# A change to a kernel

A Trainium2 kernel in raw Bass. Each change is traced through the code before it is run; then its result is given, and at the end why.

## The inputs

From the reference program:

~~~python
kernel_name = 'mk_macaron_d1_jaxref_r4_9f8d67'
~~~

The reference program's inputs, by name, type and shape:

~~~text
L0_attn_x: float32 [1, 4096, 256]
L0_attn_Wq: float32 [256, 256]
L0_attn_bq: float32 [256]
L0_attn_Wk: float32 [256, 256]
L0_attn_bk: float32 [256]
L0_attn_Wv: float32 [256, 256]
L0_attn_bv: float32 [256]
L0_attn_Wo: float32 [256, 256]
L0_attn_bo: float32 [256]
L0_ffn_router_weight: float32 [256, 8]
L0_ffn_gate_up_proj: float32 [8, 256, 512]
L0_ffn_gate_up_proj_bias: float32 [8, 512]
L0_ffn_down_proj: float32 [8, 256, 256]
L0_ffn_down_proj_bias: float32 [8, 256]
~~~

## The kernel

This version passes the check below. Parts that the changes do not touch are left out, as marked.

~~~python
from contextlib import ExitStack
import concourse.bass as bass
from concourse import mybir
ALU = mybir.AluOpType
ACT = mybir.ActivationFunctionType
AX = mybir.AxisListType
F32 = mybir.dt.float32
F32R = mybir.dt.float32r
BF16 = mybir.dt.bfloat16
I32 = mybir.dt.int32
U32 = mybir.dt.uint32
P = 128
T, H = 4096, 256
NT = T // P
NG = NT // 2
KC = H // P
E, I = 8, 256
F = 2 * I
TOPK = 2
HEADS, HD = 16, 16
ROT = 5
NQ = TOPK * NT
NS = T * TOPK // P + E
NP = NS // 2
FULL = T * TOPK // P + E - 1
RING = 4
QC = 8
QK = QC // 2
NQC = NQ // QC
PAD = 16
LIMIT, ALPHA = 7.0, 1.702
EPS = 1e-5
GLU_LIMIT = 6.9999536
MASKED = -3.0e38
SKIP = 16384.0
C_ID, C_UP, C_BLK = 0, P, 2 * P
C_COS = 3 * P
C_SIN = C_COS + NT
C_P = C_SIN + NT * ROT
C_EPS = C_P + 2
C_E = C_EPS + 1
NCONST = C_E + E
NB = F + H
Q32, Q64 = 32, 64
WORK = 8192
def halves(s):
    return min(2, FULL - 2 * s) if isinstance(s, int) else 2
def wait(eng, sem, n):
    if not (isinstance(n, int) and n <= 0):
        eng.wait_ge(sem, n)
def repeat(eng, count, body):
    body(0)
    with eng.Fori(1, count) as it:
        body(it)
def stages(eng, step):
    for g in range(4):
        step(g, g, 0)
    with eng.Fori(1, NG // 4 - 1) as it:
        for j in range(4):
            step(it * 4 + j, j, it)
    for g in range(NG - 4, NG):
        step(g, g % 4, g // 4)
class Steps:
    def __init__(self, eng, sem, passed):
        self.eng, self.sem, self.passed, self.n, self.done_in_body = eng, sem, passed, 0, 0
    def hold(self):
        self.eng.sem_inc(self.passed, 1)
    def mark(self, ins):
        self.n = self.n + 1
        self.done_in_body += 1
        ins.then_inc(self.sem, 1)
        return self.n
    def need(self, n):
        self.eng.wait_ge(self.sem, n)
    def done(self, ins):
        self.need(self.mark(ins))
    def stages(self, per, step):
        for g in range(4):
            step(g, g, 0)
        base = self.n
        with self.eng.Fori(1, NG // 4 - 1) as it:
            self.n, self.done_in_body = base + (it - 1) * per, 0
            for j in range(4):
                step(it * 4 + j, j, it)
            assert self.done_in_body == per, self.done_in_body
        self.n = base + (NG // 4 - 2) * per
        for g in range(NG - 4, NG):
            step(g, g % 4, g // 4)
    def loop(self, count, per, body):
        base = self.n
        body(0)
        with self.eng.Fori(1, count) as it:
            self.n, self.done_in_body = base + it * per, 0
            body(it)
            assert self.done_in_body == per, self.done_in_body
        self.n = base + count * per
def build(nc, x, Wq, bq, Wk, bk, Wv, bv, Wo, bo, Wr, Wup, bup, Wdn, bdn, consts, out):
    ctx = ExitStack()
    def sb(name, shape, dt):
        return ctx.enter_context(nc.sbuf_tensor(name, shape, dt))
    def sem(name):
        return ctx.enter_context(nc.semaphore(name))
    def scratch(name, shape, dt=F32):
        return nc.dram_tensor(name, shape, dt).ap()
    with ctx:
# ... lines 106 to 120 left out
        cst = sb("cst", [P, NCONST], F32)
# ... lines 122 to 138 left out
        ps = ctx.enter_context(nc.psum_tensor("ps", [P, 8, 512], F32))
# ... lines 140 to 157 left out
        xn_f = [area(at, 2, H) for at in (0, 512, 2560, 7232)]
# ... lines 159 to 169 left out
        xn_a = area(2048, 4, 2, H)
        qk = area(4096, 2, 2, 2 * H)
        rotr = area(6144, 2, 2 * HEADS, ROT)
        roti = area(6464, 2, 2 * HEADS, ROT)
# ... lines 174 to 204 left out
            def __init__(self, n):
                s = self.s = lambda name: sem(f"{name}{n}")
                self.var, self.sd, self.norm_in, self.xn = s("var"), s("sd"), s("norm_in"), s("xn")
                self.x_T, self.x_hi, self.x_lo = s("x_T"), s("x_hi"), s("x_lo")
# ... lines 209 to 228 left out
        L = [Layer(0), Layer(1)]
        A = Norm(2)
        qk_ps, qk_sb, rot_parts, rot_done = sem("qk_ps"), sem("qk_sb"), sem("rot_parts"), sem("rot_done")
        xn_hi, xn_lo, rot_cos = sem("xn_hi"), sem("xn_lo"), sem("rot_cos")
# ... lines 233 to 243 left out
        def pair(v, g):
            return v[:, bass.ds(g * 2, 2)]
        def hot(b):
            at = 3136 + b * 1376
            return (area(at, QK, P, 2, dt=BF16), area(at + 512, QK, NS, 2, dt=BF16),
                    area(at + 800, 2, QK, NS * 2, dt=BF16).rearrange("p v k (j r) -> p v k j r", r=2))
        @block.sync
        def _(sp):
            sp.dma_start(cst[:, :], consts).then_inc(consts_loaded, 16)
            def load_x(c):
                sp.dma_start(xs[:, 8 * c:8 * c + 8, :], x_v[:, 8 * c:8 * c + 8, :]).then_inc(x_loaded[c], 16)
            load_x(0)
            load_x(1)
            def load_raw(e, b):
                sp.dma_start(raw[:, b, 0:KC * F].rearrange("p (c f) -> p c f", c=KC),
                             Wup[bass.ds(e, 1)].rearrange("a (c p) f -> p (a c) f", p=P)).then_inc(raw_loaded[b], 16)
                sp.dma_start(first_row[:, b, :], Wup[bass.ds(e, 1), 0:1, :].rearrange("a r f -> (a r) f").to_broadcast(
                    [P, F])).then_inc(raw_loaded[b], 16)
                sp.dma_start(up_bias[:, b, :], bup[bass.ds(e, 1)]).then_inc(raw_loaded[b], 16)
                sp.dma_start(raw[:, b, KC * F:KC * (F + H)].rearrange("p (c f) -> p c f", c=KC),
                             Wdn[bass.ds(e, 1)].rearrange("a (c p) f -> p (a c) f", p=P)).then_inc(raw_loaded[b], 16)
            load_raw(0, 0)
            def store_xn(g, j, it):
                static = isinstance(g, int)
                sp.wait_ge(L[0].xn, g + 1)
                sp.dma_start(pair(xn_v[0], g)[:, :, 0:H - 1], xn_f[j][:, :, 1:H]).then_inc(L[0].xn_stored[j], 16)
                if static and g == 0:
                    load_raw(1, 1)
# ... lines 272 to 285 left out
            def wait_scattered(n):
                for k in range(RING):
                    sp.wait_ge(L[n].scattered[k], 16 * sum(halves(s) for s in range(k, NP, RING)))
# ... lines 289 to 312 left out
            def finish(g, j, more):
                sp.wait_ge(L[1].y_used, g + 1)
                if more:
                    sp.dma_start(ybuf[:, j], pair(y_v[1], g + 4)).then_inc(L[1].y_loaded[j], 16)
                sp.dma_start(pair(out_v, g), pair(xs, g)).then_inc(out_stored, 16)
# ... lines 318 to 324 left out
        def _(pool):
            st = Steps(pool, pool_step, pool_passed)
            pool.dma_start(wr[:, :, :], Wr.rearrange("(c p) e -> p c e", p=P)).then_inc(router_loaded, 16)
            numbers_v = numbers[:, :].rearrange("p (n k) -> p n k", k=2)
            def make_iotas():
                for k, (dst, n, pattern, base) in enumerate((
                        (iotaS, P, [[1, P], [0, 2]], 0),
                        (iotaJ, NS, [[1, NS], [0, 2]], 0),
                        (numbers_v, NQ // 2, [[2, NQ // 2], [1, 2]], 1))):
                    st.done(nc.gpsimd.iota(iint[:, 0:n * 2], pattern=pattern, base=base, channel_multiplier=0))
                    st.done(nc.gpsimd.tensor_copy(dst[:, :, :], iint[:, 0:n * 2].rearrange("p (a b) -> p a b", b=2)))
            nc.gpsimd.memset(bstage, 0.0).then_inc(bias_zeroed, 1)
            make_iotas()
            pool.sem_inc(iotas_made, 1)
            def low(c, b, parts):
                pool.wait_ge(raw_hi, c + 1)
                for dst, src, hi in parts:
                    for a in range(KC):
                        for f in range(0, dst.shape[-1], H):
                            ins = nc.gpsimd.tensor_tensor(dst[:, a, f:f + H], src[:, a, f:f + H],
                                                          hi[:, a, f:f + H].bitcast(F32), ALU.subtract)
                ins.then_inc(raw_lo, 1)
            def body(it):
                for b in range(2):
                    e = it * 2 + b
                    w = [dn_w[h][:, :, bass.ds(e, 1), :].rearrange("p c a f -> p c (a f)") for h in range(2)]
                    low(e, b, [(w[1], raw[:, b, KC * F:KC * (F + H)].rearrange("p (c f) -> p c f", c=KC), w[0])])
# ... lines 352 to 354 left out
            def experts(n):
                l = L[n]
                for stored in l.xn_stored:
                    pool.wait_ge(stored, 16 * (NG // len(l.xn_stored)))
                pool.wait_ge(l.gates_stored, 16)
                pool.wait_ge(l.routed, 1)
                nc.gpsimd.memset(xg[:, :, :, 0:1], 1.0).then_inc(l.ones_in, 1)
                def gather(s):
                    k = s % RING
                    for u in range(halves(s)):
                        pool.indirect_dma_start(xg[:, k, u, 1:H + 1], None, xn_dram[n],
                                                bass.IndirectOffsetOnAxis(ap=gidx[:, 2 * s + u:2 * s + u + 1], axis=0)
                                                ).then_inc(l.gathered[k], 16)
                def scatter(s):
                    k = s % RING
                    pool.wait_ge(l.y_sb, s + 1)
                    for u in range(halves(s)):
                        pool.indirect_dma_start(y_dram[n],
                                                bass.IndirectOffsetOnAxis(ap=sidx[:, 2 * s + u:2 * s + u + 1], axis=0),
                                                ysb[:, k, u, :], None, bounds_check=T * TOPK - 1,
                                                oob_is_err=False).then_inc(l.scattered[k], 16)
                for s in range(RING):
                    gather(s)
                for s in range(NP):
                    if s + RING < NP:
                        pool.wait_ge(l.x_lo, s + 1)
                        gather(s + RING)
                    if s >= 2:
# ... lines 383 to 386 left out
            def first_pass(g, j, it):
                b = j % 2
                pool.wait_ge(xn_hi, g + 1)
                for u in range(2):
                    ins = nc.gpsimd.tensor_tensor(xn1[1][:, b, u, 0:H], xn_a[:, j, u],
                                                  xn1[0][:, b, u, 0:H].bitcast(F32), ALU.subtract)
                ins.then_inc(xn_lo, 1)
                v = qk[:, b].rearrange("p u (h j c) -> p u h j c", j=HD // 2, c=2)
                pool.wait_ge(rot_cos, g + 1)
                r, i = v[:, :, :, 0:ROT, 0], v[:, :, :, 0:ROT, 1]
                for u in range(2):
                    nc.gpsimd.tensor_tensor(r[:, u], r[:, u], rotr[:, u], ALU.subtract)
                for u in range(2):
                    ins = nc.gpsimd.tensor_tensor(i[:, u], i[:, u], roti[:, u], ALU.add)
                ins.then_inc(rot_done, 1)
                pool.wait_ge(k_hi, g + 1)
                for u in range(2):
                    ins = nc.gpsimd.tensor_tensor(aT[1][:, u].rearrange("p c k -> p (c k)"), qk[:, b, u, H:2 * H],
                                                  aT[0][:, u].rearrange("p c k -> p (c k)").bitcast(F32), ALU.subtract)
                ins.then_inc(k_lo, 1)
            stages(pool, first_pass)
            pool.wait_ge(mid_dve, 4)
            for b in range(2):
                pool.wait_ge(q_stored[b], 16 * (NG // 2))
            make_iotas()
            pool.sem_inc(iotas_made, 1)
            experts(1)
        @block.scalar
        def _(act):
            def high_up(e, b):
                act.wait_ge(folded, e + 1)
                into = raw[0:1, b, 0:F].rearrange("p (f c) -> p f c", c=2)
                rows = up_bias[:, b, :].rearrange("p (f c) -> p f c", c=2)
                nc.scalar.activation(into[:, :, 0], rows[:, :, 0], ACT.Copy)
                nc.scalar.activation(into[:, :, 1], rows[:, :, 1], ACT.Copy, bias=1.0).then_inc(bias_in, 1)
                act.wait_ge(bias_in, e + 1)
                nc.scalar.activation(up_w[0][:, :, bass.ds(e, 1), :].rearrange("p c a f -> p c (a f)"),
                                     raw[:, b, 0:KC * F].rearrange("p (c f) -> p c f", c=KC),
                                     ACT.Copy).then_inc(up_hi, 1)
            def high_down(e, b):
                nc.scalar.activation(dn_w[0][:, :, bass.ds(e, 1), :].rearrange("p c a f -> p c (a f)"),
                                     raw[:, b, KC * F:KC * (F + H)].rearrange("p (c f) -> p c f", c=KC),
                                     ACT.Copy).then_inc(raw_hi, 1)
            def sqrt_var(l, b, g):
                act.wait_ge(l.var, g + 1)
                nc.scalar.activation(small[:, 8 + 2 * b:10 + 2 * b],
                                     sbmv[:, 4 * b:4 * b + 4].rearrange("p (u c) -> p u c", c=2)[:, :, 1],
                                     ACT.Sqrt, bias=cst[:, C_EPS:C_EPS + 1]).then_inc(l.sd, 1)
            def normalise(g, j, stored):
                act.wait_ge(L[0].norm_in, g + 1)
                wait(act, L[0].xn_stored[j], 16 * stored)
                b = j % 2
                for u in range(2):
                    ins = nc.scalar.activation(xn_f[j][:, u, :],
                                               xs[:, bass.ds(g * 2 + u, 1), :].rearrange("p a h -> p (a h)"), ACT.Identity,
                                               bias=small[:, 2 * b + u:1 + 2 * b + u],
                                               scale=small[:, 12 + 2 * b + u:13 + 2 * b + u])
                ins.then_inc(L[0].xn, 1)
            def xn_out(l, n, g, b):
                act.wait_ge(l.xn_T, g + 1)
                if n == 1:
                    act.dma_start(pair(xn_v[n], g)[:, :, 0:H - 1], xn_r[:, b, :, 1:H]).then_inc(l.xn_stored[b], 16)
                nc.scalar.activation(xTf[:, b], ps[:, b, :].rearrange("p (u c t) -> p u c t", u=2, c=KC),
                                     ACT.Copy).then_inc(l.xn_Tsb, 1)
            def logits_out(l, g, b):
                act.wait_ge(l.logits, g + 1)
                nc.scalar.activation(pair(logit, g), ps[:, 6 + b, 0:2 * E].rearrange("p (u e) -> p u e", u=2),
                                     ACT.Copy).then_inc(l.logit_sb, 1)
            def norm_step(l, n, g, b, first=False, down=None):
                if n == 1 and not (isinstance(g, int) and g == NG - 1):
                    sqrt_var(l, 1 - b, g + 1)
                if down is not None:
                    down()
                xn_out(l, n, g, b)
                if not first:
                    logits_out(l, g - 1, 1 - b)
            sqrt_var(L[0], 0, 0)
            sqrt_var(L[0], 1, 1)
            normalise(0, 0, 0)
            act.wait_ge(bias_zeroed, 1)
            for q in (0, Q32, Q64):
                act.dma_start(bstage[q:q + E, F:NB], bdn).then_inc(bias_loaded, 16)
                for src, at in ((bq, 0), (bk, H), (bo, F)):
                    act.dma_start(bstage[q + E:q + E + 1, at:at + H],
                                  src.rearrange("(a o) -> a o", a=1)).then_inc(bias_loaded, 16)
            def first_norm(g, j, it):
                static = isinstance(g, int)
                down = None
                if not (static and g == NG - 1):
                    normalise(g + 1, (j + 1) % 4, it + (j == 3))
                if j % 2 == 0 and not (static and g == 0):
                    down = lambda: high_down(it * 2 + j // 2 - 1, 1 - j // 2)
                norm_step(L[0], 0, g, j % 2, first=static and g == 0, down=down)
                if not (static and g + 2 >= NG):
                    sqrt_var(L[0], j % 2, g + 2)
                if j % 2:
                    high_up(it * 2 + j // 2, j // 2)
            stages(act, first_norm)
            high_down(E - 1, 1)
# ... lines 486 to 489 left out
            def gates(n):
# ... lines 491 to 496 left out
                for ch in range(NQC):
# ... lines 498 to 500 left out
                    _, ht, values = hot(ch % 2)
                    nc.scalar.activation(values[:, 1], ht, ACT.Copy, scale=cst[:, C_P:C_P + 1]).then_inc(l.hot_hi, 1)
                    if ch == 1:
                        act.wait_ge(l.names_T, 1)
                        nc.scalar.activation(expert[:, :], ps[0:1, 5, 0:NS], ACT.Copy).then_inc(l.names, 1)
            def experts(l):
                def x_hi(s, b):
                    act.wait_ge(l.x_T, s + 1)
                    n = halves(s)
                    nc.scalar.activation(xT[0][:, b, 0:n],
                                         ps[:, b, :].rearrange("p (u c t) -> p u c t", u=2, c=KC)[:, 0:n], ACT.Copy).then_inc(l.x_hi, 1)
                def a_hi(s, b):
                    act.wait_ge(l.a_T, s + 1)
                    wait(act, l.y_ps, s - 1)
                    n = halves(s)
                    nc.scalar.activation(aTb[b][0][:, 0:n],
                                         ps[:, 6, :].rearrange("p (u c t) -> p u c t", u=2, c=KC)[:, 0:n], ACT.Copy).then_inc(l.a_hi, 1)
                def half_glu(s, b, u):
                    if u == 0:
                        wait(act, l.act, s - 1)
                    act.wait_ge(l.gu, s * 2 + u + 1)
                    nc.scalar.activation(glu[:, b, u, :],
                                         ps[:, 2 + 2 * b + u, :].rearrange("p (f c) -> p f c", c=2)[:, :, 0],
                                         ACT.Gelu_apprx_sigmoid).then_inc(l.glu, 1)
                def y_out(s, k, rounds):
                    act.wait_ge(l.y_ps, s + 1)
                    wait(act, l.scattered[k], 32 * rounds)
                    act.wait_ge(l.x_lo, s + 1)
                    for u in range(halves(s)):
                        ins = nc.scalar.activation(ysb[:, k, u, :], ps[:, 7, u * H:(u + 1) * H], ACT.Copy,
                                                   scale=slot_gate[:, k, u:u + 1])
                    ins.then_inc(l.y_sb, 1)
                def step(s, d, it):
                    b = (1 + d) % 2
                    if not (isinstance(s, int) and s + 1 >= NP):
                        x_hi(s + 1, 1 - b)
                    half_glu(s, b, 0)
                    a_hi(s - 1, 1 - b)
                    if halves(s) == 2:
                        half_glu(s, b, 1)
                    if not (isinstance(s, int) and s < 2):
                        y_out(s - 2, (d + 3) % RING, it - (d == 0))
                x_hi(0, 0)
                x_hi(1, 1)
                for u in range(2):
                    half_glu(0, 0, u)
                def body(it):
                    for d in range(RING):
                        step(it * RING + 1 + d, d, it)
                body(0)
                body(1)
                with act.Fori(2, (NP - 1) // RING) as it:
                    body(it)
                for s in range((NP - 1) // RING * RING + 1, NP):
                    step(s, (s - 1) % RING, (s - 1) // RING)
# ... lines 556 to 560 left out
            def xT_high(g, b):
                act.wait_ge(A.x_T, g + 1)
                nc.scalar.activation(xT[0][:, b], ps[:, b, :].rearrange("p (u c t) -> p u c t", u=2, c=KC),
                                     ACT.Copy).then_inc(A.x_hi, 1)
            def qk_out(g, b, k):
                wait(act, q_stored[b], 16 * k)
                wait(act, k_lo, g - 1)
                for u in range(2):
                    act.wait_ge(qk_ps, g * 2 + u + 1)
                    ins = nc.scalar.activation(qk[:, b, u, :], ps[:, 2 + 2 * b + u, :], ACT.Copy)
                ins.then_inc(qk_sb, 1)
            def xn_high(g, j):
                wait(act, g_used, g - 1)
                nc.scalar.activation(xn1[0][:, j % 2, :, 0:H], xn_a[:, j], ACT.Copy).then_inc(xn_hi, 1)
            def scale_cos(g, b):
                act.wait_ge(rot_parts, g + 1)
                for u in range(2):
                    w = qk[:, b, u, :].rearrange("p (h j c) -> p h j c", j=HD // 2, c=2)
                    ins = nc.scalar.activation(w[:, :, 0, :], w[:, :, 0, :], ACT.Copy,
                                               scale=cst[:, bass.ds(g * 2 + (C_COS + u), 1)])
                ins.then_inc(rot_cos, 1)
            def store_q(g, b):
                act.dma_start(pair(q_dram, g), qk[:, b, :, 0:H]).then_inc(q_stored[b], 16)
            def k_high(g, b):
                act.wait_ge(rot_done, g + 1)
                wait(act, g_used, g)
                nc.scalar.activation(aT[0].rearrange("p u c k -> p u (c k)"), qk[:, b, :, H:2 * H],
                                     ACT.Copy).then_inc(k_hi, 1)
            def first_pass(g, j, it):
                b, static = j % 2, isinstance(g, int)
                if not (static and g < 2):
                    xn_high(g - 2, (j + 2) % 4)
                    scale_cos(g - 2, b)
                if not (static and not 1 <= g <= NG):
                    qk_out(g - 1, 1 - b, it * 2 + (j - 1) // 2)
                if not (static and g >= NG):
                    xT_high(g, b)
                if not (static and g >= NG - 1):
                    sqrt_var(A, 1 - b, g + 1)
                if not (static and g < 2):
                    k_high(g - 2, b)
                    store_q(g - 2, b)
# ... lines 603 to 606 left out
            def q_high(g, b):
                act.wait_ge(q_T, g + 1)
                nc.scalar.activation(xT[0][:, b], ps[:, 2 + b, :].rearrange("p (u c t) -> p u c t", u=2, c=KC),
                                     ACT.Copy).then_inc(q_hi, 1)
# ... lines 611 to 617 left out
            def second_pass(g, j, it):
                b = j % 2
                static = isinstance(g, int)
                if not (static and g + 3 >= NG):
                    q_high(g + 3, 1 - b)
                norm_step(L[1], 1, g, b, first=static and g == 0)
# ... lines 624 to 628 left out
        def _(pe):
            def transpose4(bank, src, n=2):
                for u in range(n):
                    for c in range(KC):
                        k = (u * KC + c) * P
                        ins = nc.tensor.transpose(ps[:, bank, k:k + P], src[:, u, c * P:(c + 1) * P], ident)
                return ins
            def bias(out, e, lo, hi):
                nc.tensor.matmul(out, select[:, bass.ds(e, 1), :].rearrange("p a m -> p (a m)"), biases[:, lo:hi],
                                 start=True, stop=False)
            def product(out, st_hi, st_lo, mv_hi, mv_lo, stop, start=False):
                nc.tensor.matmul(out, st_hi, mv_hi, start=start, stop=False)
                nc.tensor.matmul(out, st_hi, mv_lo, start=False, stop=False)
                return nc.tensor.matmul(out, st_lo, mv_hi, start=False, stop=stop)
# ... lines 643 to 645 left out
            def xn_transpose(l, g, j):
                pe.wait_ge(l.xn, g + 1)
                transpose4(j % 2, xn_r[:, j % 2] if l is L[1] else xn_f[j]).then_inc(l.xn_T, 1)
            def logits(l, g, b):
                pe.wait_ge(l.xn_Tsb, g + 1)
                for u in range(2):
                    for c in range(KC):
                        ins = nc.tensor.matmul(ps[:, 6 + b, u * E:(u + 1) * E], xTf[:, b, u, c, :],
                                               wr[:, c, :], start=(c == 0), stop=(c == KC - 1))
                ins.then_inc(l.logits, 1)
            def layer_norm_loop(l):
                xn_transpose(l, 0, 0)
                def step(g, j, it):
                    if not (isinstance(g, int) and g == NG - 1):
                        xn_transpose(l, g + 1, (j + 1) % 4)
                    logits(l, g, j % 2)
                stages(pe, step)
# ... lines 663 to 682 left out
            def experts(l):
# ... lines 684 to 689 left out
                def load_names(s, k):
                    pe.load(names[k], expert[0:1, bass.ds(s * 2, 2)])
                def named(k):
                    return [pe.snap(r, min_val=0, max_val=E - 1) for r in names[k]]
                def x_transpose(s, b, k, rounds):
                    pe.wait_ge(l.gathered[k], 32 * rounds + 16 * halves(s))
                    transpose4(b, xg[:, k], halves(s)).then_inc(l.x_T, 1)
                def up(s, b, u, e):
                    if u == 0:
                        pe.wait_ge(l.x_lo, s + 1)
                    o = ps[:, 2 + 2 * b + u, :]
                    for c in range(KC):
                        ins = product(o, xT[0][:, b, u, c, :], xT[1][:, b, u, c, :], up_w[0][:, c, bass.ds(e, 1), :],
                                      up_w[1][:, c, bass.ds(e, 1), :], c == KC - 1, start=c == 0)
                    ins.then_inc(l.gu, 1)
                def a_transpose(s, b):
                    pe.wait_ge(l.act, s + 1)
                    wait(pe, l.a_lo, s)
                    transpose4(6, act_v[:, b], halves(s)).then_inc(l.a_T, 1)
                def down(s, b, e):
                    pe.wait_ge(l.a_lo, s + 1)
                    wait(pe, l.y_sb, s)
                    for u in range(halves(s)):
                        o = ps[:, 7, u * H:(u + 1) * H]
                        bias(o, e[u], F, NB)
                        for c in range(KC):
                            ins = product(o, aTb[b][0][:, u, c, :], aTb[b][1][:, u, c, :],
                                          dn_w[0][:, c, bass.ds(e[u], 1), :], dn_w[1][:, c, bass.ds(e[u], 1), :],
                                          c == KC - 1)
                    ins.then_inc(l.y_ps, 1)
                def step(s, d, it):
                    b, last = (1 + d) % 2, isinstance(s, int) and s + 1 >= NP
                    if not last:
                        x_transpose(s + 1, 1 - b, (d + 2) % RING, it + (d + 2) // RING)
                    e = named((d + 1) % RING)
                    up(s, b, 0, e[0])
                    if not last:
                        load_names(s + 1, (d + 2) % RING)
                    a_transpose(s - 1, 1 - b)
                    if halves(s) == 2:
                        up(s, b, 1, e[1])
                    if not (isinstance(s, int) and s < 2):
                        down(s - 2, b, named((d + 3) % RING))
                x_transpose(0, 0, 0, 0)
                x_transpose(1, 1, 1, 0)
                load_names(0, 0)
                load_names(1, 1)
                e = named(0)
                for u in range(2):
                    up(0, 0, u, e[u])
                def body(it):
                    for d in range(RING):
                        step(it * RING + 1 + d, d, it)
                repeat(pe, (NP - 1) // RING, body)
                for s in range((NP - 1) // RING * RING + 1, NP):
                    step(s, (s - 1) % RING, (s - 1) // RING)
                down(NP - 2, 0, named((NP - 2) % RING))
                a_transpose(NP - 1, 1)
                down(NP - 1, 1, named((NP - 1) % RING))
# ... lines 749 to 751 left out
            def a_in(g, j):
                pe.wait_ge(A.xn, g + 1)
                transpose4(j % 2, xn_a[:, j]).then_inc(A.x_T, 1)
            def project(g, b):
                for u in range(2):
                    o = ps[:, 2 + 2 * b + u, :]
                    if u == 0:
                        pe.wait_ge(A.x_lo, g + 1)
                    bias(o, E, 0, F)
                    for c in range(KC):
                        ins = product(o, xT[0][:, b, u, c, :], xT[1][:, b, u, c, :], qk_w[0][:, c, :], qk_w[1][:, c, :],
                                      c == KC - 1)
                    ins.then_inc(qk_ps, 1)
            def key_sums(g, b, first=False, last=False):
                pe.wait_ge(k_lo, g + 1)
                for u in range(2):
                    for a in range(KC):
                        o = ps[:, 6 + a, 0:H + 2]
                        hi, lo = aT[0][:, u, a, :], aT[1][:, u, a, :]
                        nc.tensor.matmul(o, hi, xn1[0][:, b, u, :], start=first and u == 0, stop=False,
                                         skip_group_check=True)
                        nc.tensor.matmul(o, hi, xn1[1][:, b, u, :], start=False, stop=False, skip_group_check=True)
                        ins = nc.tensor.matmul(o, lo, xn1[0][:, b, u, :], start=False, stop=last and u == 1,
                                               skip_group_check=True)
                ins.then_inc(g_used, 1)
            def first_pass(g, j, it):
                static = isinstance(g, int)
                if not (static and not 1 <= g <= NG):
                    project(g - 1, (j + 1) % 2)
                if not (static and g >= NG):
                    a_in(g, j)
                if not (static and g < 3):
                    key_sums(g - 3, (j + 1) % 2, first=static and g == 3, last=static and g == NG + 2)
# ... lines 785 to 787 left out
            def q_transpose(g, j, k):
                pe.wait_ge(q_loaded[j], 16 * (k + 1))
                transpose4(2 + j % 2, qin[:, j]).then_inc(q_T, 1)
# ... lines 791 to 814 left out
            def attend(g, b):
                for u in range(2):
                    o = ps[:, 4 + b, u * H:(u + 1) * H]
                    if u == 0:
                        wait(pe, x_done, g - 1)
                    bias(o, E, F, NB)
                    if u == 0:
                        pe.wait_ge(q_lo, g + 1)
                    for a in range(KC):
                        ins = product(o, xT[0][:, b, u, a, :], xT[1][:, b, u, a, :], qk_w[0][:, a, 0:H],
                                      qk_w[1][:, a, 0:H], a == KC - 1)
                ins.then_inc(o_ps, 1)
# ... lines 827 to 831 left out
            def second_pass(g, j, it):
                b, static = j % 2, isinstance(g, int)
                if not (static and g + 3 >= NG):
                    q_transpose(g + 3, (j + 3) % 4, it + (j + 3) // 4)
                if not (static and g + 2 >= NG):
                    attend(g + 2, b)
                xn_transpose(l, g, b)
                if not (static and g < 1):
                    logits(l, g - 1, 1 - b)
# ... lines 841 to 845 left out
        def _(dve):
# ... lines 847 to 849 left out
            v.memset(ones[:, :], 1.0)
            v.tensor_copy(upper[:, :], cst[:, C_UP:C_UP + P]).then_inc(consts_made, 1)
            rows = small[:, 16:17 + E]
            def make_select():
                st.done(v.tensor_tensor(rows, ident[:, 0:E + 1], ident[:, Q32:Q32 + E + 1], ALU.add))
                st.done(v.tensor_tensor(rows, rows, ident[:, Q64:Q64 + E + 1], ALU.add))
                st.done(v.tensor_copy(select[:, :, :], rows[:, :, None].to_broadcast([P, E + 1, P])))
            def split_biases():
                dve.wait_ge(bias_loaded, 16 * 12)
                st.done(v.tensor_copy(biases[:, :], bstage))
                st.done(v.tensor_tensor(bstage, bstage, biases[:, :], ALU.subtract))
                for q in (Q32, Q64):
                    st.done(v.tensor_copy(biases[q:q + 32, :], bstage[q:q + 32]))
                st.done(v.tensor_tensor(bstage[Q64:Q64 + 32], bstage[Q64:Q64 + 32], biases[Q64:Q64 + 32, :], ALU.subtract))
                v.tensor_copy(biases[Q64:Q64 + 32, :], bstage[Q64:Q64 + 32]).then_inc(bias_split, 1)
            def fold(e, b, k):
                dve.wait_ge(raw_loaded[b], 64 * (k + 1))
                w = raw[:, b, 0:KC * F].rearrange("p (c f) -> p c f", c=KC)
                v.tensor_tensor(w, w, first_row[:, b, None, :].to_broadcast([P, KC, F]), ALU.subtract).then_inc(folded, 1)
            def low_up(e, b):
                dve.wait_ge(up_hi, e + 1)
                w = [up_w[h][:, :, bass.ds(e, 1), :].rearrange("p c a f -> p c (a f)") for h in range(2)]
                v.tensor_tensor(w[1], raw[:, b, 0:KC * F].rearrange("p (c f) -> p c f", c=KC), w[0].bitcast(F32),
                                ALU.subtract).then_inc(up_lo, 1)
            mv = [[sbmv[:, 4 * b + 2 * u:4 * b + 2 * u + 2] for u in range(2)] for b in range(2)]
            def moment(b, c):
                return sbmv[:, 4 * b:4 * b + 4].rearrange("p (u c) -> p u c", c=2)[:, :, c]
            def moments(l, g, b):
                st.hold()
                for u in range(2):
                    ins = v.bn_stats(bst[:, b, u, :], xs[:, bass.ds(g * 2 + u, 1), :].rearrange("p a h -> p (a h)"))
                st.done(ins)
                st.hold()
                for u in range(2):
                    ins = v.bn_aggr(mv[b][u], bst[:, b, u, :])
                ins.then_inc(l.var, 1)
            def inverse(l, g, b):
                dve.wait_ge(l.sd, g + 1)
                return st.mark(v.reciprocal(small[:, 12 + 2 * b:14 + 2 * b], small[:, 8 + 2 * b:10 + 2 * b]))
            def normalise(l, dst, g, b, inverted):
                st.need(inverted)
                for u in range(2):
                    ins = v.tensor_scalar(dst[:, u, 0:H], xs[:, bass.ds(g * 2 + u, 1), :].rearrange("p a h -> p (a h)"),
                                          mv[b][u][:, 0:1], small[:, 12 + 2 * b + u:13 + 2 * b + u],
                                          ALU.subtract, ALU.mult)
                ins.then_inc(l.xn, 1)
            def scale_and_shift(l, g, b):
                wait(dve, l.xn, g - 1)
                st.need(inverse(l, g, b))
                v.scalar_tensor_tensor(out=small[:, 2 * b:2 + 2 * b], in0=moment(b, 0), scalar=-1.0,
                                       in1=small[:, 12 + 2 * b:14 + 2 * b], op0=ALU.mult,
                                       op1=ALU.mult).then_inc(l.norm_in, 1)
# ... lines 902 to 925 left out
            def route(n):
# ... lines 927 to 946 left out
                for k in range(TOPK):
# ... lines 948 to 953 left out
                    if k == 0:
                        st.done(v.scalar_tensor_tensor(out=lg, in0=oh[0], scalar=MASKED, in1=lg,
                                                       op0=ALU.mult, op1=ALU.add))
                v.tensor_tensor(small[:, 16:16 + NT], top[:, 1, :], top[:, 0, :], ALU.subtract).then_inc(l.gap, 1)
                if n == 0:
                    low_up(E - 1, 1)
                for stored in l.xn_stored:
                    dve.wait_ge(stored, 16 * (NG // len(l.xn_stored)))
                v.tensor_tensor(mask.rearrange("p (i e) -> p i e", e=E), oh[0], oh[1], ALU.add).then_inc(l.mask, 1)
                for k in range(2):
                    st.done(v.memset(scan[k][:, 0:PAD, :], 0.0))
# ... lines 965 to 993 left out
                st.done(v.tensor_scalar(name_col[:, 1:E], before[:, 1:E], 2.0, cst[:, C_P:C_P + 1], ALU.mult, ALU.is_le))
                v.tensor_reduce(name_col[:, 0:1], name_col[:, 1:E], AX.X, ALU.add).then_inc(l.name_col, 1)
                if n == 0:
                    dve.wait_ge(raw_lo, E + 1)
                for ch in range(NQC):
# ... lines 999 to 1001 left out
                    def column(src, n):
                        return src[:, ch * QC:(ch + 1) * QC].rearrange("p (k r) -> p k r", r=2)[:, :, None, :].to_broadcast(
                            [P, QK, n, 2])
# ... lines 1005 to 1007 left out
                    dve.wait_ge(l.hot_tile, ch + 1)
                    v.tensor_tensor(values[:, 0], column(numbers[:, :], NS), ht, ALU.mult).then_inc(l.hot, 1)
                dve.wait_ge(l.hot_used, NQC)
                st.done(v.tensor_copy(nam[:, 1, :], ps[:, 3, 0:NS]))
# ... lines 1012 to 1024 left out
            def experts(l):
                def x_lo(s, b, k):
                    dve.wait_ge(l.x_hi, s + 1)
                    n = halves(s)
                    for u in range(n):
                        v.scalar_tensor_tensor(out=slot_gate[:, k, u:u + 1], in0=xg[:, k, u, H:H + 1],
                                               scalar=sign[:, bass.ds(s * 2 + u, 1)],
                                               in1=second[:, bass.ds(s * 2 + u, 1)], op0=ALU.mult, op1=ALU.add)
                    v.tensor_tensor(xT[1][:, b, 0:n],
                                    ps[:, b, :].rearrange("p (u c t) -> p u c t", u=2, c=KC)[:, 0:n],
                                    xT[0][:, b, 0:n].bitcast(F32), ALU.subtract).then_inc(l.x_lo, 1)
                def a_lo(s, b):
                    dve.wait_ge(l.a_hi, s + 1)
                    n = halves(s)
                    v.tensor_tensor(aTb[b][1][:, 0:n],
                                    ps[:, 6, :].rearrange("p (u c t) -> p u c t", u=2, c=KC)[:, 0:n],
                                    aTb[b][0][:, 0:n].bitcast(F32), ALU.subtract).then_inc(l.a_lo, 1)
                def clip(s, b, u):
                    if u == 0:
                        wait(dve, l.act, s)
                    dve.wait_ge(l.glu, s * 2 + u + 1)
                    return v.tensor_scalar(upv[:, u, :],
                                           ps[:, 2 + 2 * b + u, :].rearrange("p (f c) -> p f c", c=2)[:, :, 1],
                                           1.0 - LIMIT, 1.0 + LIMIT, ALU.max, ALU.min)
                def activate(s, b, between=None):
                    n = halves(s)
                    ins = clip(s, b, 0)
                    if between is not None:
                        between()
                    if n == 2:
                        ins = clip(s, b, 1)
                    st.done(ins)
                    v.scalar_tensor_tensor(out=act_v[:, b, 0:n], in0=glu[:, b, 0:n], scalar=GLU_LIMIT,
                                           in1=upv[:, 0:n, :], op0=ALU.min, op1=ALU.mult).then_inc(l.act, 1)
                x_lo(0, 0, 0)
                x_lo(1, 1, 1)
                activate(0, 0)
                def step(s, d):
                    b = (1 + d) % 2
                    if not (isinstance(s, int) and s + 1 >= NP):
                        x_lo(s + 1, 1 - b, (d + 2) % RING)
                    activate(s, b, lambda: a_lo(s - 1, 1 - b))
                def body(it):
                    for d in range(RING):
                        step(it * RING + 1 + d, d)
                st.loop((NP - 1) // RING, RING, body)
                for s in range((NP - 1) // RING * RING + 1, NP):
                    step(s, (s - 1) % RING)
                a_lo(NP - 1, 1)
            def combine(l, g, j, k, between=None):
                dve.wait_ge(l.y_loaded[j], 16 * (k + 1))
                def add(c):
                    return v.tensor_tensor(pair(xs, g), pair(xs, g), ybuf[:, j, :, c, :], ALU.add)
                first = st.mark(add(0))
                if between is not None:
                    between()
                st.need(first)
                add(1).then_inc(l.y_used, 1)
            route(0)
            experts(L[0])
            def xT_low(g, b):
                dve.wait_ge(A.x_hi, g + 1)
                v.tensor_tensor(xT[1][:, b], ps[:, b, :].rearrange("p (u c t) -> p u c t", u=2, c=KC),
                                xT[0][:, b].bitcast(F32), ALU.subtract).then_inc(A.x_lo, 1)
            def rotate(g, b):
                dve.wait_ge(qk_sb, g + 1)
                wait(dve, rot_done, g)
                for u in range(2):
                    w = qk[:, b, u, :].rearrange("p (h j c) -> p h j c", j=HD // 2, c=2)
                    sin = cst[:, bass.ds(g * 2 * ROT + (C_SIN + u * ROT), ROT)][:, None, :].to_broadcast(
                        [P, 2 * HEADS, ROT])
                    v.tensor_tensor(rotr[:, u], w[:, :, 0:ROT, 1], sin, ALU.mult)
                    ins = v.tensor_tensor(roti[:, u], w[:, :, 0:ROT, 0], sin, ALU.mult)
                ins.then_inc(rot_parts, 1)
            def first_pass(g, j, it):
                b, static = j % 2, isinstance(g, int)
                inverted = inverse(A, g, b)
                def turn_and_normalise():
                    if not (static and g < 2):
                        rotate(g - 2, b)
                    normalise(A, xn_a[:, j], g, b, inverted)
                if not (static and g == NG - 1):
                    combine(L[0], g + 1, 1 - b, it * 2 + (j + 1) // 2, turn_and_normalise)
                else:
                    turn_and_normalise()
                if not (static and g == NG - 1):
                    dve.wait_ge(L[0].y_used, g + 2)
                    moments(A, g + 1, 1 - b)
                xT_low(g, b)
            combine(L[0], 0, 0, 0)
            dve.wait_ge(L[0].y_used, 1)
            v.memset(xn1[0][:, :, :, H:H + 1].bitcast(F32), 1.0)
            v.memset(xn1[0][:, :, :, H + 1:H + 2].bitcast(F32), 0.0)
            v.memset(xn1[1][:, :, :, H:H + 2].bitcast(F32), 0.0)
# ... lines 1119 to 1122 left out
            def q_low(g, b):
                dve.wait_ge(q_hi, g + 1)
                v.tensor_tensor(xT[1][:, b], ps[:, 2 + b, :].rearrange("p (u c t) -> p u c t", u=2, c=KC),
                                xT[0][:, b].bitcast(F32), ALU.subtract).then_inc(q_lo, 1)
            dve.wait_ge(g_used, NG)
            v.tensor_copy(gsb, ps[:, 6:8, 0:H + 2]).then_inc(mid_dve, 1)
# ... lines 1129 to 1133 left out
            v.tensor_tensor(sT, ps[:, 5, 0:KC * P].rearrange("p (a k) -> p a k", a=KC),
                            cst[:, None, C_BLK:C_BLK + P].to_broadcast([P, KC, P]), ALU.mult).then_inc(mid_dve, 1)
            q_low(1, 1)
            dve.wait_ge(m_hi, 1)
            v.tensor_tensor(qk_w[1][:, :, 0:H], ps[:, 4, :].rearrange("p (a o) -> p a o", a=KC),
                            qk_w[0][:, :, 0:H].bitcast(F32), ALU.subtract).then_inc(m_lo, 1)
            dve.wait_ge(m_lo, 1)
            v.engine_nop().then_inc(mid_dve, 1)
            l1 = L[1]
            def add_out(g, b):
                dve.wait_ge(o_ps, g + 1)
                xr = pair(xs, g)
                v.tensor_tensor(xr, xr, ps[:, 4 + b, :].rearrange("p (u h) -> p u h", u=2), ALU.add).then_inc(x_done, 1)
            def second_pass(g, j, it):
                b, static = j % 2, isinstance(g, int)
                k = it * 2 + j // 2
                inverted = inverse(l1, g, b)
                if not (static and g + 1 >= NG):
                    add_out(g + 1, 1 - b)
                wait(dve, l1.xn_stored[b], 16 * k)
                normalise(l1, xn_r[:, b], g, b, inverted)
                if not (static and g + 1 >= NG):
# ... lines 1156 to 1166 left out
            def last_body(it):
                for j in range(4):
                    combine(l1, it * 4 + j, j, it)
            st.loop(NG // 4, 4, last_body)
_INS = ["L0_attn_x", "L0_attn_Wq", "L0_attn_bq", "L0_attn_Wk", "L0_attn_bk", "L0_attn_Wv", "L0_attn_bv",
# ... lines 1172 to 1190 left out
def kernel(**inputs):
# ... lines 1192 to 1197 left out
    args = [nc.dram_tensor(name, a.shape, mybir.dt.from_np(a.dtype), kind="ExternalInput").ap()
            for name, a in arrays.items()]
    out = nc.dram_tensor("out", (1, T, H), F32, kind="ExternalOutput").ap()
# ... lines 1201 to 1204 left out
~~~

## The check

Each version is built for the chip and then run in the instruction-level simulator with its race detector on. The run must end, and the outputs must be finite and agree with the reference within bounds. A version can fail by a data race, a semaphore race, a deadlock, NaN or inf, wrong values, a read of memory that it has not written, or a refusal by the build. The simulator fills memory that was never written with NaN and refuses most reads of bytes that still belong to an earlier tile.

## Change 1, to the kernel above

~~~diff
--- before.py
+++ after.py
@@ -393,12 +393,10 @@
                 ins.then_inc(xn_lo, 1)
                 v = qk[:, b].rearrange("p u (h j c) -> p u h j c", j=HD // 2, c=2)
                 pool.wait_ge(rot_cos, g + 1)
+                pool.wait_ge(rot_parts, g + 1)
                 r, i = v[:, :, :, 0:ROT, 0], v[:, :, :, 0:ROT, 1]
-                for u in range(2):
-                    nc.gpsimd.tensor_tensor(r[:, u], r[:, u], rotr[:, u], ALU.subtract)
-                for u in range(2):
-                    ins = nc.gpsimd.tensor_tensor(i[:, u], i[:, u], roti[:, u], ALU.add)
-                ins.then_inc(rot_done, 1)
+                nc.gpsimd.tensor_tensor(r, r, rotr, ALU.subtract)
+                nc.gpsimd.tensor_tensor(i, i, roti, ALU.add).then_inc(rot_done, 1)
                 pool.wait_ge(k_hi, g + 1)
                 for u in range(2):
                     ins = nc.gpsimd.tensor_tensor(aT[1][:, u].rearrange("p c k -> p (c k)"), qk[:, b, u, H:2 * H],
@@ -432,16 +430,14 @@
                 nc.scalar.activation(small[:, 8 + 2 * b:10 + 2 * b],
                                      sbmv[:, 4 * b:4 * b + 4].rearrange("p (u c) -> p u c", c=2)[:, :, 1],
                                      ACT.Sqrt, bias=cst[:, C_EPS:C_EPS + 1]).then_inc(l.sd, 1)
-            def normalise(g, j, stored):
-                act.wait_ge(L[0].norm_in, g + 1)
-                wait(act, L[0].xn_stored[j], 16 * stored)
-                b = j % 2
+            def normalise(l, dst, g, b):
+                act.wait_ge(l.norm_in, g + 1)
                 for u in range(2):
-                    ins = nc.scalar.activation(xn_f[j][:, u, :],
+                    ins = nc.scalar.activation(dst[:, u, :],
                                                xs[:, bass.ds(g * 2 + u, 1), :].rearrange("p a h -> p (a h)"), ACT.Identity,
                                                bias=small[:, 2 * b + u:1 + 2 * b + u],
                                                scale=small[:, 12 + 2 * b + u:13 + 2 * b + u])
-                ins.then_inc(L[0].xn, 1)
+                ins.then_inc(l.xn, 1)
             def xn_out(l, n, g, b):
                 act.wait_ge(l.xn_T, g + 1)
                 if n == 1:
@@ -462,7 +458,7 @@
                     logits_out(l, g - 1, 1 - b)
             sqrt_var(L[0], 0, 0)
             sqrt_var(L[0], 1, 1)
-            normalise(0, 0, 0)
+            normalise(L[0], xn_f[0], 0, 0)
             act.wait_ge(bias_zeroed, 1)
             for q in (0, Q32, Q64):
                 act.dma_start(bstage[q:q + E, F:NB], bdn).then_inc(bias_loaded, 16)
@@ -473,7 +469,9 @@
                 static = isinstance(g, int)
                 down = None
                 if not (static and g == NG - 1):
-                    normalise(g + 1, (j + 1) % 4, it + (j == 3))
+                    k = (j + 1) % 4
+                    wait(act, L[0].xn_stored[k], 16 * (it + (j == 3)))
+                    normalise(L[0], xn_f[k], g + 1, k % 2)
                 if j % 2 == 0 and not (static and g == 0):
                     down = lambda: high_down(it * 2 + j // 2 - 1, 1 - j // 2)
                 norm_step(L[0], 0, g, j % 2, first=static and g == 0, down=down)
@@ -541,9 +539,9 @@
                     if not (isinstance(s, int) and s < 2):
                         y_out(s - 2, (d + 3) % RING, it - (d == 0))
                 x_hi(0, 0)
+                half_glu(0, 0, 0)
                 x_hi(1, 1)
-                for u in range(2):
-                    half_glu(0, 0, u)
+                half_glu(0, 0, 1)
                 def body(it):
                     for d in range(RING):
                         step(it * RING + 1 + d, d, it)
@@ -573,7 +571,7 @@
                 wait(act, g_used, g - 1)
                 nc.scalar.activation(xn1[0][:, j % 2, :, 0:H], xn_a[:, j], ACT.Copy).then_inc(xn_hi, 1)
             def scale_cos(g, b):
-                act.wait_ge(rot_parts, g + 1)
+                act.wait_ge(qk_sb, g + 1)
                 for u in range(2):
                     w = qk[:, b, u, :].rearrange("p (h j c) -> p h j c", j=HD // 2, c=2)
                     ins = nc.scalar.activation(w[:, :, 0, :], w[:, :, 0, :], ACT.Copy,
@@ -588,6 +586,9 @@
                                      ACT.Copy).then_inc(k_hi, 1)
             def first_pass(g, j, it):
                 b, static = j % 2, isinstance(g, int)
+                if not (static and g >= NG):
+                    wait(act, xn_lo, g - 3)
+                    normalise(A, xn_a[:, j], g, b)
                 if not (static and g < 2):
                     xn_high(g - 2, (j + 2) % 4)
                     scale_cos(g - 2, b)
@@ -730,13 +731,13 @@
                         up(s, b, 1, e[1])
                     if not (isinstance(s, int) and s < 2):
                         down(s - 2, b, named((d + 3) % RING))
-                x_transpose(0, 0, 0, 0)
-                x_transpose(1, 1, 1, 0)
                 load_names(0, 0)
                 load_names(1, 1)
+                x_transpose(0, 0, 0, 0)
                 e = named(0)
-                for u in range(2):
-                    up(0, 0, u, e[u])
+                up(0, 0, 0, e[0])
+                x_transpose(1, 1, 1, 0)
+                up(0, 0, 1, e[1])
                 def body(it):
                     for d in range(RING):
                         step(it * RING + 1 + d, d, it)
@@ -1057,8 +1058,7 @@
                     v.scalar_tensor_tensor(out=act_v[:, b, 0:n], in0=glu[:, b, 0:n], scalar=GLU_LIMIT,
                                            in1=upv[:, 0:n, :], op0=ALU.min, op1=ALU.mult).then_inc(l.act, 1)
                 x_lo(0, 0, 0)
-                x_lo(1, 1, 1)
-                activate(0, 0)
+                activate(0, 0, lambda: x_lo(1, 1, 1))
                 def step(s, d):
                     b = (1 + d) % 2
                     if not (isinstance(s, int) and s + 1 >= NP):
@@ -1087,26 +1087,23 @@
                 v.tensor_tensor(xT[1][:, b], ps[:, b, :].rearrange("p (u c t) -> p u c t", u=2, c=KC),
                                 xT[0][:, b].bitcast(F32), ALU.subtract).then_inc(A.x_lo, 1)
             def rotate(g, b):
-                dve.wait_ge(qk_sb, g + 1)
+                dve.wait_ge(qk_ps, g * 2 + 2)
                 wait(dve, rot_done, g)
-                for u in range(2):
-                    w = qk[:, b, u, :].rearrange("p (h j c) -> p h j c", j=HD // 2, c=2)
-                    sin = cst[:, bass.ds(g * 2 * ROT + (C_SIN + u * ROT), ROT)][:, None, :].to_broadcast(
-                        [P, 2 * HEADS, ROT])
-                    v.tensor_tensor(rotr[:, u], w[:, :, 0:ROT, 1], sin, ALU.mult)
-                    ins = v.tensor_tensor(roti[:, u], w[:, :, 0:ROT, 0], sin, ALU.mult)
-                ins.then_inc(rot_parts, 1)
+                w = ps[:, 2 + 2 * b:4 + 2 * b, :].rearrange("p u (h j c) -> p u h j c", j=HD // 2, c=2)
+                sin = cst[:, bass.ds(g * 2 * ROT + C_SIN, 2 * ROT)].rearrange("p (u j) -> p u j", u=2)[
+                    :, :, None, :].to_broadcast([P, 2, 2 * HEADS, ROT])
+                v.tensor_tensor(rotr, w[:, :, :, 0:ROT, 1], sin, ALU.mult)
+                v.tensor_tensor(roti, w[:, :, :, 0:ROT, 0], sin, ALU.mult).then_inc(rot_parts, 1)
             def first_pass(g, j, it):
                 b, static = j % 2, isinstance(g, int)
-                inverted = inverse(A, g, b)
-                def turn_and_normalise():
+                scale_and_shift(A, g, b)
+                def turn():
                     if not (static and g < 2):
                         rotate(g - 2, b)
-                    normalise(A, xn_a[:, j], g, b, inverted)
                 if not (static and g == NG - 1):
-                    combine(L[0], g + 1, 1 - b, it * 2 + (j + 1) // 2, turn_and_normalise)
+                    combine(L[0], g + 1, 1 - b, it * 2 + (j + 1) // 2, turn)
                 else:
-                    turn_and_normalise()
+                    turn()
                 if not (static and g == NG - 1):
                     dve.wait_ge(L[0].y_used, g + 2)
                     moments(A, g + 1, 1 - b)
~~~

### Trace

1. The hunks in order.
 - Pool `first_pass`: adds a wait on `rot_parts`. The per-`u` subtract and add on `qk[:, b]` with `rotr`/`roti` become one instruction each.
 - ACT `normalise`: now takes layer and destination. The `xn_stored` wait moves to the caller in `first_norm`.
 - ACT experts prologue: order becomes `x_hi(0)`, `half_glu(0,0,0)`, `x_hi(1)`, `half_glu(0,0,1)`.
 - ACT `scale_cos`: waits on `qk_sb`, not `rot_parts`.
 - ACT `first_pass`: adds `wait(act, xn_lo, g - 3)` and `normalise(A, xn_a[:, j], g, b)`.
 - PE experts prologue: `load_names` first, `x_transpose(1, ...)` after `up(0, 0, 0, e[0])`.
 - DVE experts prologue: `x_lo(1, 1, 1)` goes between the two clips.
 - DVE `rotate`: reads PSUM banks 2+2b and 3+2b, waits on `qk_ps`, one instruction per product.
 - DVE `first_pass`: `scale_and_shift(A, g, b)` replaces inverse plus normalise.

2. Layer 0 norm. Old g=1 call: `normalise(1, 1, 0)`, parity 1, no stored wait. New: k=1, wait count 0, `xn_f[1]`, parity 1. At j=3, it=1 (g=7): k=0, count 16*2, the same as before. Only the order of two waits in a row differs, and both must pass before the write. This closes equal.

3. Experts prologue, run by hand. PE loads names, transposes slot 0 to bank 0 (`x_T`=1). ACT `x_hi(0)` gives `x_hi`=1, DVE `x_lo(0)` gives `x_lo`=1. PE `up(0,0,0)` waits for `x_lo` 1 and gives `gu`=1, then writes bank 1 (`x_T`=2) and goes on to bank 3 (`gu`=2). ACT: `gu` 1, `x_T` 2, `gu` 2, in the order PE makes them. DVE: clip 0 needs `glu` 1, `x_lo(1)` needs `x_hi` 2, clip 1 needs `glu` 2. No cycle. PE's next write of bank 0 is `x_transpose(2, ...)`, after its wait for `x_lo` 1, so both readers of bank 0 are finished. The start of PE `experts` is partly left out; its waits stand ahead of both old and new calls.

4. Does `A` have `norm_in`? The printed initialiser creates `var, sd, norm_in, xn` together, and `A` already uses three of these. The class head is left out. Only DVE `scale_and_shift` would increment `A.norm_in`, and only ACT would increment `A.xn`, so each wait has one source.

5. Step counts on DVE. The old body marked `inverse`, one `combine` and one `moments`; `scale_and_shift` marks only `inverse`. The sum per body is unchanged, so the assertion in `stages` holds as before.

6. Reuse of `small`. At g=6, b=0, `inverse` writes columns 12:14, which ACT `normalise(A, ..., 4, 0)` reads. `wait(dve, l.xn, g - 1)` waits for 5, the completion of group 4. The same wait covers columns 0:2. `st.need(inverse(...))` covers the read of the reciprocal by the next DVE instruction. The sd columns are read by `inverse(4)`, waited for, before the moments whose `var` lets ACT overwrite them. The mean is read on DVE before a later `bn_aggr` rewrites it; DVE waits for `inverse(5)` in between, behind it in the strict FIFO. This is sound.

7. Reuse of `xn_a[:, j]`. At g=4, slot 0 held group 0. Readers: PE `a_in(0)`, ACT `xn_high(0)`, Pool's subtract. ACT waits for `xn_lo` 1, which Pool gives after its subtract, itself after `xn_hi` 1. ACT `xT_high(0)` waited for `x_T` 1, hence for PE. At g=3 the count is 0 and slot 3 is fresh. At g=NG-1=15 the count is 12, group 11, slot 3. The first writes also follow DVE's `norm_in`, which follows `y_loaded[0]`; the `area` map is partly left out, and no newly exposed overlap shows in print.

8. `xs`: ACT reads pair g after `norm_in`, behind DVE's `wait_ge(L[0].y_used, g + 2)` of the trip before. The later overwrite is `add_out`, behind `o_ps` from PE, which had waited for `A.xn`. Ordered.

9. Can the new wait on `norm_in` close a cycle? ACT trip 6 needs DVE trip 6 to start, hence DVE trip 5 to end: `A.x_hi` 6 from ACT trip 5, and `rotate(3)` with `qk_ps` 8 (PE trip 4) and `rot_done` 3. The latter is Pool group 2, fed by `rot_cos` of ACT trip 4 and `rot_parts` of DVE trip 4. All are earlier trips. Pool's `xn_lo` 3 needs `xn_hi` 3, ACT trip 4, and `k_hi` 2, ACT trip 3. ACT's `k_high(4)` in trip 6 needs `rot_parts` 5 from DVE trip 6, which needs no later ACT item. No cycle.

10. Operands of `rotate`. `w` is [128, 2, 32, 8, 2], sliced to [128, 2, 32, 5] with steps 512, 16, 2. `sin` has steps 5, 0, 1 over 2, 32, 5; columns `g*10 + u*5 + j` match the old ones. One PSUM tensor input and one SBUF input are legal on VectorE (the Trainium skill, PSUM page: at most one). Three free dimensions already occur with `column`. On Pool everything is in SBUF and `qk` steps 512 over u. All legal.

11. Values. `rotate` formerly read `qk` before the cosine scaling; now it reads the unscaled PSUM. ACT scales after its own `qk_sb`, and Pool waits for `rot_cos` and `rot_parts`. The products are the same. `rotr` is reused after `rot_done` g.

12. PE overwrite of the banks DVE reads: `project(6)` writes 2 and 3 after `x_lo` 7, from `xT_low` in DVE trip 6, behind `rotate(4)` in DVE's FIFO. Closed. At the end `key_sums(15)` waits for `k_lo` 16, which follows `rot_parts` 16, before PE's middle part.

13. Do ACT and DVE read one bank at once? The Trainium skill's PSUM page says two engines' reads of one bank and quadrant collide. `qk_out(4)` runs in ACT trip 5, before `sqrt_var(A, ..., 6)`. DVE's `rotate(4)` in trip 6 follows `inverse`, which waits for `sd` 7. Ordered. For `rotate(14)`, `xT_low(15)` waits for `x_hi` 16, after `qk_out(14)`. For `rotate(15)`, after trip 15, the printed waits are `qk_ps` 32 and `rot_done` 15. The latter leads to `scale_cos(14)`, which ACT issues before `qk_out(15)`. So the printed waits leave two reads of banks 4 and 5 unordered. They are reads only, so no value is overwritten; a bank conflict would need them to overlap. The call of `rotate(15)` and what stands around it are left out. Pool's two passes of 320 elements for group 14 delay DVE while ACT copies, which makes the overlap narrow but not excluded.

14. Weighing. Counts, slots, shapes and values all close. The riskiest new access is DVE's PSUM read in `rotate`; in the loop it is closed by `dve.wait_ge(l.sd, g + 1)` and against PE by `pe.wait_ge(A.x_lo, g + 1)`. The last group's read beside ACT's read is the one open place, possible rather than certain. The forecast is a pass, with a bank conflict at that tail as the main alternative.

Verdict before the run: it passes the check (chance of passing: 62 in 100).

### Result

The version failed with a data race.

~~~text
PsumBankConflict: PSUM bank conflict (core 0): DVE READ(ps) and the earlier Activation READ(ps) both use PSUM bank 4, partitions 0-31, and nothing orders them: the earlier instruction is Activation instruction #518 and engine DVE is only synchronized with Activation instructions through #517.
Prior Instruction I-2682 : ACT Activation wait:S[qk_ps]>=31 out=[dt.float32@work_set+5120:[[8192, 128], [1, 512]]] in=[dt.float32@ps_set+2048:[[4096, 128], [1, 512]], 0, 1, 0] func=ActivationFunctionType.Copy 
Current Instruction I-8522 : DVE TensorTensor wait:S[rot_done]>=15 out=[dt.float32@work_set+6144:[[8192, 128], [1, 320]]] in=[dt.float32@ps_set+2049:[[4096, 128], [16, 64], [2, 5]], dt.float32@cst_set+566:[[587, 128], [5, 2], [0, 32], [1, 5]]] op=AluOpType.mult 
  Fi
~~~

## Trying a fix

Step 13 found this fault: ACT #518, waiting for `qk_ps` 31, is `qk_out(15)` at `u` 0, and the DVE read waiting for `rot_done` 15 is `rotate(15)`. ACT is known only through #517. The message is cut after "Fi". Waiting on `qk_sb` orders DVE behind both copies.

~~~diff
--- before.py
+++ after.py
@@ -1088,5 +1088,5 @@
                                 xT[0][:, b].bitcast(F32), ALU.subtract).then_inc(A.x_lo, 1)
             def rotate(g, b):
-                dve.wait_ge(qk_ps, g * 2 + 2)
+                dve.wait_ge(qk_sb, g + 1)
                 wait(dve, rot_done, g)
                 w = ps[:, 2 + 2 * b:4 + 2 * b, :].rearrange("p u (h j c) -> p u h j c", j=HD // 2, c=2)
~~~

`qk_sb` g + 1 comes from the second copy of `qk_out(g)`, and ACT had waited for both `qk_ps` counts, so PE's writes stay ordered too. `qk_out(15)` needs `k_lo` 14, hence `rot_parts` 14, never `rotate(15)`: no cycle. In the loop `sd` already orders the same copies. No step count or space changes. The remaining risk is a later fault that the early stop hid, perhaps in left-out lines; a pass is likely. Chance of passing: 88 in 100.

The patched version passed the check.

The run confirms that the wait on `qk_sb` removes the conflict and that no later fault was hidden in what it ran; the patched version was not run on a chip. The patch cures the fault. It gives up the overlap of the last group's products with ACT's copies, while `rotate` still reads PSUM and `scale_cos` still need not wait for it.

## Why change 1 failed

The deciding rule is the Trainium skill's PSUM page: two engines on one bank and quadrant at once collide, a ScalarE read with a VectorE read included. Before the change `rotate` read `qk` in SBUF, so DVE did not touch these banks there. On a chip an overlap raises `PSUM_COLLISION`, and the readers mostly get wrong data; whether these two overlap in time there is not run.

The trace in hindsight. Step 13 reached the exact pair and then softened it: "They are reads only, so no value is overwritten", with an overlap "narrow but not excluded". Step 14 forecast a pass on that.

Neither excuse holds. The page cited in that step lists read against read as a collision after which the readers mostly get wrong data, and the check asks for an order, not for an overlap in time.

The narrowness was never computed either. In the failing version the second copy of `qk_out(15)`, of bank 5, waits for `qk_ps` 32, one of the two counts that release `rotate(15)`. No printed wait keeps DVE off either bank while ACT still copies it.

Step 12's order against PE holds, and so does step 13's cover for groups 4 and 14.

To carry over. When one engine's read moves from an SBUF copy to the PSUM bank that another engine copied it from, find a wait that orders it, before or after, against the copying engine's own read of that bank for every group, the last one after the loop included. A producer's semaphore does not order two readers, and two reads by different engines in one bank and quadrant are enough for a bank conflict.
